# A change to a kernel

A Trainium2 kernel in raw Bass for eight cores. Each change is traced through the code before it is run; then its result is given, and at the end why.

## The inputs

The reference program's inputs, by name, type and shape, before any split over the cores:

~~~text
L0_attn_x: float32 [2, 2048, 256]
L0_attn_Wq: float32 [256, 256]
L0_attn_bq: float32 [256]
L0_attn_Wk: float32 [256, 256]
L0_attn_bk: float32 [256]
L0_attn_Wv: float32 [256, 256]
L0_attn_bv: float32 [256]
L0_attn_Wo: float32 [256, 256]
L0_attn_bo: float32 [256]
L0_attn_W_cross: float32 [16, 16, 16]
L0_attn_shift_weights: float32 [16, 8]
L0_attn_gate: float32 [16]
L0_ffn_w1_w: float32 [1024, 256]
L0_ffn_w1_s: float32 [1024]
L0_ffn_w2_w: float32 [1024, 256]
L0_ffn_w2_s: float32 [1024]
L0_ffn_h1_w: float32 [1024, 1024]
L0_ffn_h1_s: float32 [1024]
L0_ffn_h2_w: float32 [1024, 1024]
L0_ffn_h2_s: float32 [1024]
L0_ffn_w3_w: float32 [256, 1024]
L0_ffn_w3_s: float32 [256]
L0_c: float32 [2, 256]
L0_wmod: float32 [256, 1536]
L1_attn_w_in: float32 [256, 768]
L1_attn_b_in: float32 [768]
L1_attn_sf_w: float32 [768, 3]
L1_attn_sf_b: float32 [768]
L1_attn_f_w1: float32 [3, 64]
L1_attn_f_b1: float32 [64]
L1_attn_freq1: float32 [64]
L1_attn_f_w2: float32 [64, 64]
L1_attn_f_b2: float32 [64]
L1_attn_freq2: float32 [64]
L1_attn_f_w3: float32 [64, 64]
L1_attn_f_b3: float32 [64]
L1_attn_freq3: float32 [64]
L1_attn_f_wout: float32 [64, 256]
L1_attn_filt_bias: float32 [256]
L1_attn_w_out: float32 [256, 256]
L1_attn_b_out: float32 [256]
L1_ffn_wqkv: float32 [2, 256, 1536]
L1_ffn_q_scale: float32 [2, 64]
L1_ffn_k_scale: float32 [2, 64]
L1_ffn_wo: float32 [2, 512, 256]
L1_ffn_ln_g: float32 [2, 256]
L1_ffn_ln_b: float32 [2, 256]
L1_ffn_w1: float32 [2, 256, 1364]
L1_ffn_b1: float32 [2, 1364]
L1_ffn_w2: float32 [2, 682, 256]
L1_ffn_b2: float32 [2, 256]
L1_c: float32 [2, 256]
L1_wmod: float32 [256, 1536]
~~~

## The kernel

This version passes the check below. Parts that the changes do not touch are left out, as marked.

~~~python
import itertools
from contextlib import ExitStack
import numpy as np
import concourse.bass as bass
from concourse import mybir
from concourse.alu_op_type import AluOpType as ALU
F32 = mybir.dt.float32
F32R = mybir.dt.float32r
BF16 = mybir.dt.bfloat16
ACT = mybir.ActivationFunctionType
AX_X = mybir.AxisListType.X
CORES = 8
NB = 2
SPLIT = CORES // NB
P = 128
D = 256
DC = D // P
S = 2048
# ... lines 19 to 22 left out
BIG = 2.0 ** 100
# ... lines 24 to 26 left out
ENDS = [sum(ROWS[:k + 1]) for k in range(SPLIT)]
# ... lines 28 to 57 left out
PI2_HI = float(np.float32(6.28125))
PI2_LO = float(TWO_PI - 6.28125)
ROUND = 1.5 * 2.0 ** 23
PI_IN = float(np.nextafter(np.float32(np.pi), np.float32(0)))
BELOW, ABOVE = 0, 1
HALF = P // 2
# ... lines 64 to 74 left out
def wait(eng, sem, count):
    if count > 0:
        eng.wait_ge(sem, count)
class Core:
    def __init__(self, nc, stack, io):
        self.nc, self.io, self.stack = nc, io, stack
        sb = lambda n, sh, d=F32: stack.enter_context(nc.sbuf_tensor(n, sh, d))
        self.X = sb("X", [P, DC, S])
        self.ones = sb("ones", [P, P])
        self.ident = sb("ident", [P, P])
        self.lower = sb("lower", [P, P], BF16)
        self.lower2 = sb("lower2", [P, 2, P], BF16)
        self.above2 = sb("above2", [P, 2, P], BF16)
        self.below2 = sb("below2", [P, 2, P], BF16)
# ... lines 89 to 92 left out
        self.PS = stack.enter_context(nc.psum_tensor("PS", [P, 8, 512], F32))
# ... lines 94 to 96 left out
        self.o_dram = dram("o_dram", [NH0, HD0 + 1, S])
        self.recip_dram = dram("recip_dram", [NH0, S])
# ... lines 99 to 102 left out
class Weights:
    def __init__(self, core, stack, tag, arrays):
        self.loaded = core.sem(tag + "loaded")
        self.buf, self.moves = {}, []
        for name, shape, sources in arrays:
            buf = stack.enter_context(core.nc.sbuf_tensor(tag + name, shape, F32))
# ... lines 109 to 120 left out
    for at in cols:
# ... lines 122 to 126 left out
def setup(core, H, weights, wm, wm_in):
# ... lines 128 to 132 left out
    net_in, decay_in, zeroed, net_ps, arg_s, sin_s, tap_ps, taps_s, spread_s, kpad_out = (
        core.sem("ft_" + n) for n in "net_in decay_in zeroed net_ps arg sin tap_ps taps spread kpad_out".split())
# ... lines 135 to 137 left out
    with ExitStack() as st:
        sb = lambda n, s, d=F32: st.enter_context(nc.sbuf_tensor(n, s, d))
# ... lines 140 to 151 left out
        with nc.Block() as block:
# ... lines 153 to 166 left out
            def _(pool):
                nc.gpsimd.memset(taps[:], 0.0).then_inc(zeroed, 1)
                nc.gpsimd.memset(core.eps[:], EPS)
                nc.gpsimd.memset(core.ones[:], 1.0 / D)
                nc.gpsimd.memset(core.ident[:], 0.0)
                nc.gpsimd.memset(core.lower[:], 0.0)
                nc.gpsimd.memset(core.lower2[:], 0.0)
                nc.gpsimd.memset(core.above2[:], 0.0)
                nc.gpsimd.memset(core.below2[:], 0.0)
# ... lines 176 to 178 left out
                nc.gpsimd.affine_select(out=core.ident[:], in_=core.ident[:], compare_op=ALU.not_equal, fill=1.0,
                                        base=0, pattern=eye, channel_multiplier=1)
                nc.gpsimd.affine_select(out=core.lower[:], in_=core.lower[:], compare_op=ALU.not_equal, fill=-BIG,
                                        base=0, pattern=eye, channel_multiplier=1)
                nc.gpsimd.affine_select(out=core.mask[:, BELOW], in_=core.mask[:, BELOW], compare_op=ALU.is_ge, fill=1.0,
                                        base=0, pattern=[[1, P]], channel_multiplier=-1)
                nc.gpsimd.affine_select(out=core.mask[:, ABOVE], in_=core.mask[:, ABOVE], compare_op=ALU.is_ge, fill=1.0,
                                        base=0, pattern=[[-1, P]], channel_multiplier=1).then_inc(picked, 1)
                for tile in range(2):
                    rows = slice(HALF * tile, HALF * (tile + 1))
                    pool.wait_ge(picked, 1 + tile)
                    for part in range(2):
                        nc.gpsimd.affine_select(out=core.lower2[rows, part], in_=core.lower2[rows, part], compare_op=ALU.not_equal,
                                                fill=-BIG, base=HALF * part, pattern=eye, channel_multiplier=1)
                        nc.gpsimd.affine_select(out=core.below2[rows, part], in_=core.below2[rows, part], compare_op=ALU.is_ge,
                                                fill=1.0, base=-HALF * part, pattern=[[1, P]], channel_multiplier=-1)
                        op = nc.gpsimd.affine_select(out=core.above2[rows, part], in_=core.above2[rows, part], compare_op=ALU.is_ge,
                                                     fill=1.0, base=HALF * part, pattern=[[-1, P]], channel_multiplier=1)
# ... lines 197 to 312 left out
class Norm:
    def __init__(self, core, st, tag, n, T, src, dst, scale, bias, ring=4):
        self.core, self.n, self.T, self.src, self.dst, self.scale, self.bias, self.ring = core, n, T, src, dst, scale, bias, ring
        self.mean, self.centred, self.squared, self.var, self.logged, self.rstd, self.normed, self.done = (
            core.sem(f"{tag}_{x}") for x in ("mean", "centred", "squared", "var", "logged", "rstd", "normed", "done"))
        sb = lambda name, sh: st.enter_context(core.nc.sbuf_tensor(f"{tag}_{name}", sh, F32))
# ... lines 319 to 326 left out
    def means(self, pe, u):
        wait(pe, self.centred, u - self.ring + 1)
        for c in range(DC):
            mm = self.core.nc.tensor.matmul(self.mean_bank(u), self.core.ones[:], self.src(c, u), start=(c == 0), stop=(c == DC - 1))
        mm.then_inc(self.mean, 1)
    def variances(self, pe, u):
        pe.wait_ge(self.squared, u + 1)
        wait(pe, self.logged, u - self.ring + 1)
        for c in range(DC):
            mm = self.core.nc.tensor.matmul(self.var_bank(u), self.core.ones[:], self.sq[u % 2][:, c], start=(c == 0), stop=(c == DC - 1))
        mm.then_inc(self.var, 1)
    def centre(self, dve, u):
        dve.wait_ge(self.mean, u + 1)
        wait(dve, self.done, u - 3)
# ... lines 341 to 343 left out
    def scale_shift(self, dve, u):
# ... lines 345 to 352 left out
        op.then_inc(self.done, 1)
# ... lines 354 to 364 left out
def layernorm(core, tag, n, T, src, dst, scale, bias, ahead, sync_work=None, pool_work=None, vector_work=None):
    nc = core.nc
    LAG = 2
    with ExitStack() as st:
        norm = Norm(core, st, tag, n, T, src, dst, scale, bias)
        with nc.Block() as block:
# ... lines 371 to 392 left out
            def _(dve):
                pipeline(lambda u: norm.centre(dve, u), lambda u: norm.scale_shift(dve, u))
                if vector_work:
                    dve.wait_ge(norm.done, n)
# ... lines 397 to 411 left out
NH0 = 16
HD0 = D // NH0
HPC = P // HD0
MS0 = HD0 // 2
NBLK = S // P
# ... lines 417 to 421 left out
PAD_ROW = 3 * HD0
STK = PAD_ROW + 1
AUG = STK + N_PARTS
RING = 4
NPT = 3
PAIRS = NBLK // 2
assert AUG <= HALF
# ... lines 429 to 437 left out
class Stacks:
    def __init__(self, core, st):
        sb = lambda n, sh: st.enter_context(core.nc.sbuf_tensor("a0s_" + n, sh, F32R))
        self.core = core
        self.QS, self.KS = [sb("QS0", [P, S])], [sb("KS0", [P, S // 2])]
# ... lines 443 to 445 left out
    def more(self, st):
        sb = lambda n, sh: st.enter_context(self.core.nc.sbuf_tensor("a0s_" + n, sh, F32R))
        self.QS += [sb(f"QS{p}", [P, S]) for p in range(1, RING)]
        self.KS += [sb(f"KS{p}", [P, S // 2]) for p in range(1, RING)]
    def load(self, queue, h, half, done, first=0, end=S):
        at, rows = HALF * half, slice(h * HD0, (h + 1) * HD0)
        by_parity = lambda ap: ap.rearrange("r (e two c) -> two r e c", two=2, c=P)[half]
        spread = lambda ap: ap.rearrange("r (e c) -> r e c", c=P)
        q, k = self.core.qk_parts[0], self.core.qk_parts[1]
        qs, ks = self.QS[h % RING], self.KS[h % RING]
        n, blocks = end - first, slice(first // 2, end // 2)
        queue.dma_start(qs[at:at + 2 * HD0, first:end].bitcast(F32),
                        q[HI:HI + 1, rows, first:end].broadcast_to([2, HD0, n])).then_inc(done, 16)
        for copy, part in enumerate((HI, LO, HI)):
            queue.dma_start(spread(ks[at + copy * HD0:at + (copy + 1) * HD0, blocks].bitcast(F32)),
                            by_parity(k[part, rows, first:end])).then_inc(done, 16)
        queue.dma_start(qs[at + 2 * HD0:at + 3 * HD0, first:end].bitcast(F32), q[LO, rows, first:end]).then_inc(done, 16)
# ... lines 463 to 473 stand in the diff
    sig, mixed, bank_full, bank_read, k_hi, q_hi, filled, pad_in, pad_cut, bias_s = (
        core.sem("a0p_" + n) for n in names.split())
    parts_out = [core.sem(f"a0p_parts_out{b}") for b in range(2)]
    h_hi, h_lo, w_hi, w_lo = (core.sem("a0p_" + n) for n in "h_hi h_lo w_hi w_lo".split())
    QW, KW_, VW = range(3)
    KI, VI, MI, QI = range(4)
    ITEMS = [(u, x) for u in range(ALL.n) for x in ((KI, VI, MI, QI) if u == 0 else (KI, VI, QI))]
    AT = {item: n for n, item in enumerate(ITEMS)}
    RINGS = 4
    def bank(item, k):
        return PS[:, 2 * (AT[item] % RINGS) + k]
# ... lines 485 to 491 stand in the diff
        Hh, Hl = ([sb(f"H_{x}{b}", [P, DC, T0], F32R) for b in range(2)] for x in ("hi", "lo"))
        Wh, Wl = (sb(f"w_{x}", [P, 3, DC, D], F32R) for x in ("hi", "lo"))
        parts = [sb(f"parts{b}", [P, 2, N_PARTS, DC, T0], F32R) for b in range(2)]
        with nc.Block() as block:
            @block.sync
            def _(sp):
                sp.dma_start(pad[:], io["pad_keys"]).then_inc(pad_in, 16)
                for u in range(ALL.n):
                    for w, x in ((1, KI), (0, QI)):
                        sp.wait_ge(bank_read, AT[u, x] + 1)
                        for part in range(N_PARTS):
                            dst = core.qk_parts[w, part].rearrange("(c p) s -> p c s", p=P)[:, :, ALL.at(u)]
                            sp.dma_start(dst, parts[u % 2][:, w, part].bitcast(F32)).then_inc(parts_out[u % 2], 16)
                    if u == 0:
                        sp.wait_ge(pad_cut, 1)
                        sp.wait_ge(filled, 2)
                        for half in range(2):
                            stacks.constants(sp, 0, half, pad_row, one_rows)
# ... lines 510 to 519 left out
            def _(act):
# ... lines 521 to 529 left out
                nc.scalar.copy(pad_row[:], pad[:]).then_inc(pad_cut, 1)
# ... lines 531 to 552 left out
            def _(dve):
# ... lines 554 to 568 left out
                for n, (u, x) in enumerate(ITEMS):
# ... lines 570 to 578 left out
                    elif x == VI:
                        dve.wait_ge(bank_full, n + 1)
                        for j in range(2):
                            dst = VV[:, u * TB + 2 * j:u * TB + 2 * j + 2, :, 0:HD0]
                            op = nc.vector.tensor_copy(dst, bank((u, x), j).rearrange("p (k h f) -> p k h f", k=2, h=NH0))
# ... lines 584 to 597 left out
            def _(pe):
                for n, (u, x) in enumerate(ITEMS):
# ... lines 600 to 611 left out
                                nc.tensor.matmul(bank((u, x), 0)[:, k * D + c * P:k * D + (c + 1) * P], wq[:, c, chunk(k)], A[:, c],
                                                 start=True, stop=True)
                        for c in range(DC):
                            mm = nc.tensor.matmul(bank((u, x), 1)[:, c:c + 1], A[:, c], bq[:, c:c + 1], start=True, stop=True)
                    elif x == VI:
                        for j in range(TB):
                            mm = products(nc, bank((u, x), j // 2)[:, (j % 2) * D:(j % 2 + 1) * D],
                                          [(h(k, chunk(j)), w(VW, k, WHOLE)) for k in range(DC)])
                    else:
                        if x == QI and u == 0:
                            pe.wait_ge(bank_read, AT[0, MI] + 1)
                        for c in range(DC):
                            mm = products(nc, bank((u, x), c), [(w(QW if x == QI else KW_, k, chunk(c)), h(k, WHOLE)) for k in range(DC)])
# ... lines 625 to 632 stand in the diff
    m_in = [core.sem(f"a0s_m_in{b}") for b in range(2)]
    o_out = [core.sem(f"a0s_o_out{b}") for b in range(2)]
    N_IN, N_ROWS, N_MAX, N_OUT = 16 * 10, 16 * 6, 16 * 2, 16 * 4
    OB, SB, P1B = 0, 1, 5
    P1_RING = 3
    SUMS_AT = 0, 1
    def width(q, j, half):
        return P * max(0, min(4 * j + 3, (q - half) // 2) - 4 * j + 1)
    def halves(q, j):
        return sorted((half for half in range(2) if width(q, j, half)), key=lambda half: is_diag(q, j, half))
    def is_diag(q, j, half):
        return q % 2 == half and q // 8 == j
    def first_query(m, qc):
        return max(2 * m * P, qc * T0, QBLK0 * P)
    def is_diag2(m, qc):
        return m >= QBLK0 // 2 and first_query(m, qc) == 2 * m * P
    def s_width(m, qc, half):
        return (qc + 1) * T0 - first_query(m, qc) - P * half * is_diag2(m, qc)
    def first_block(g, kt):
# ... lines 652 to 657 stand in the diff
        SCORES = lambda columns, diag: columns / 2.2 + 20 + 110 * diag
        VALUES = lambda kt: max(460, sum(T0 - P * first_block(g, kt) for g in range(4)) / 2.33 + 250)
        ISSUE, SEEN, TO_VECTOR, CUT, TURN, TURNED, LEAVE, RELOAD = 30, 100, 200, 1750, 250, 3900, 590, 4000
        VECTOR_SOON, SCALAR_SOON = 1200, 900
        first = [(h, q, j, half) for h in range(NH0) for q in range(QBLK0, NBLK) for j in range(q // 8 + 1) for half in halves(q, j)]
        second = [(*s, half) for s in S2 for half in range(2)]
        third = [(h, kt) for h in range(NH0) for kt in range(NBLK)]
        at, tile, dve, act = 0.0, [0.0, 0.0], 0.0, 0.0
        read, written, freed, summed, left, placed, turns = [], [], [], {}, {}, {}, []
        n1 = n2 = n3 = 0
        out = []
        while n1 < len(first) or n2 < len(second) or n3 < len(third) or turns:
            while len(freed) < len(written) // 2:
                h, m, qc = S2[len(freed)]
                behind = PAIRS * h + m - NPT
                if behind >= 0 and behind not in summed or h and (m, qc) == SUMS_AT and PAIRS * h - 1 not in summed:
                    break
                act = max(act, written[2 * len(freed) + 1] + TO_VECTOR, summed.get(behind, 0))
                act += SCALAR(sum(s_width(m, qc, half) for half in range(2))) + 170 * is_diag2(m, qc)
                freed.append(act)
                if h and (m, qc) == SUMS_AT:
                    left[h - 1] = act = max(act, summed[PAIRS * h - 1] + TO_VECTOR) + LEAVE
# ... lines 680 to 683 left out
            if n1 < len(first):
                h, q, j, half = first[n1]
                begin = max(at, slot, tile[half])
                if h < RING:
                    ready.append((begin, 1 if dve - begin < VECTOR_SOON else 5, "p"))
                elif PAIRS * (h - RING + 1) - 1 in summed:
                    begin = max(begin, summed[PAIRS * (h - RING + 1) - 1] + RELOAD)
                    ready.append((begin, 1 if dve - begin < VECTOR_SOON else 5, "p"))
            if n2 < len(second) and second[n2][0] in placed and n2 // 2 - 2 < len(freed):
                h, m, qc, half = second[n2]
                begin = max(at, placed[h], tile[half], freed[n2 // 2 - 2] + SEEN if n2 >= 4 else 0)
                ready.append((begin, 2 if act - begin < SCALAR_SOON else 4, "s"))
            if n3 < len(third):
                h, kt = third[n3]
                last = S2_AT[h, kt // 2, 3]
                if last < len(freed) and (h == 0 or kt or h - 1 in left):
                    ready.append((max(at, freed[last] + SEEN, left[h - 1] + SEEN if h and not kt else 0, *tile), 3, "o"))
            begin, _, what = min(ready)
            if what == "t":
                h = turns.pop(0)[0]
                tile, at = [begin + TURN] * 2, begin + ISSUE
                dve = max(dve, begin + TURN + TO_VECTOR) + VECTOR(P)
                read.append(dve)
                placed[h] = dve + TURNED
                out.append((what, (h,)))
            elif what == "p":
                h, q, j, half = first[n1]
                tile[half], at = begin + SCORES(width(q, j, half), 0), begin + ISSUE
                dve = max(dve, tile[half] + TO_VECTOR) + VECTOR(width(q, j, half))
                read.append(dve)
                out.append((what, first[n1]))
                n1 += 1
                if n1 == len(first) or first[n1][0] != h:
                    dve += 250
# ... lines 718 to 724 stand in the diff
            else:
                h, kt = third[n3]
                tile = [begin + VALUES(kt)] * 2
                at = tile[0] - 50
                if kt % 2:
                    summed[PAIRS * h + kt // 2] = tile[0]
                out.append((what, third[n3]))
                n3 += 1
        return out
    ORDER = order()
    P1 = [key for what, key in ORDER if what in "pt"]
    P1_AT = {key: slot for slot, key in enumerate(P1)}
    tile_of = lambda key: 0 if len(key) == 1 else key[3]
    P1_DONE = {key: sum(tile_of(k) == tile_of(key) for k in P1[:slot + 1]) for slot, key in enumerate(P1)}
    LATE = [slot for slot, key in enumerate(P1) if len(key) > 1 and is_diag(*key[1:])]
    P1_FIRST = {h: next(key for key in P1 if key[0] == h and len(key) > 1) for h in range(NH0)}
    with ExitStack() as st:
        sb = lambda n, sh, d=F32: st.enter_context(nc.sbuf_tensor("a0s_" + n, sh, d))
        stacks.more(st)
        QS, KS = stacks.QS, stacks.KS
        VU = [sb(f"VU{p}", [P, NBLK, HD0 + 1]) for p in range(RING)]
        PT = [sb(f"PT{k}", [P, 2, S]) for k in range(NPT)]
        mx = [sb(f"mx{b}", [P, NBLK, 4]) for b in range(2)]
        neg = [sb(f"neg{b}", [P, NBLK]) for b in range(2)]
        coarse = [sb(f"coarse{b}", [P, NBLK], BF16) for b in range(2)]
# ... lines 750 to 754 left out
        with nc.Block() as block:
            spread = lambda ap: ap.rearrange("r (e c) -> r e c", c=P)
            @block.sync
            def _(sp):
                def maxima(h):
                    sp.wait_ge(m_sb, h + 1)
                    for half in range(2):
                        dst = QS[h % RING][HALF * half + STK:HALF * half + AUG, :].bitcast(F32)
                        sp.dma_start(spread(dst), mrow[h % 2][:].bitcast(F32)).then_inc(m_in[h % 2], 16)
                stacks.load(sp, 0, 0, stacks.first_in[ALL.n - 1], S - T0)
                for h in range(1, RING):
                    for half in range(2):
                        stacks.load(sp, h, half, stack_in[h % RING])
                        stacks.constants(sp, h, half, pad_row, one_rows)
                maxima(0)
                for h in range(NH0):
                    if h + 1 < NH0:
                        maxima(h + 1)
                    if h + RING < NH0:
                        sp.wait_ge(pv_done, PAIRS * (h + 1))
                        for half in range(2):
                            stacks.load(sp, h + RING, half, stack_in[h % RING])
                    sp.wait_ge(o_sb, h + 1)
# ... lines 778 to 782 left out
                for b in range(2):
                    sp.wait_ge(o_out[b], N_OUT * NH0 // 2)
            @block.gpsimd
            def _(pool):
                def unpack(h):
                    wait(pool, pv_done, PAIRS * (h - RING + 1))
                    nc.gpsimd.tensor_copy(VU[h % RING][:], VV[:, :, h, :]).then_inc(vu, 1)
                def split(h):
                    b = h % 2
                    pool.wait_ge(neg_s, h + 1)
                    if h >= 2:
                        pool.wait_ge(p1_ps[0], P1_DONE[h - 2,])
                    nc.gpsimd.tensor_copy(coarse[b][:], neg[b][:]).then_inc(coarse_s, 1)
                    pool.wait_ge(coarse_s, h + 1)
                    nc.gpsimd.tensor_copy(mparts[b][:, HI], coarse[b][:]).then_inc(part_s, 1)
# ... lines 798 to 805 stand in the diff
            def _(dve):
                for b in range(2):
                    nc.vector.memset(mx[b][:], -3e38).then_inc(mx_set, 1)
                    nc.vector.memset(mparts[b][:], 0.0).then_inc(neg_clear, 1)
                nc.vector.memset(late[:], 0.0).then_inc(mx_set, 1)
                dve.wait_ge(mx_set, 3)
                nc.vector.tensor_scalar(late[:, T0 - P:], core.mask[:, ABOVE], -BIG, None, ALU.mult).then_inc(mx_set, 1)
                dve.wait_ge(mx_set, 4)
                dve.wait_ge(neg_clear, 2)
                for slot, key in enumerate(P1):
                    h, ps = key[0], PS[:, P1B + slot % P1_RING]
                    dve.wait_ge(p1_ps[tile_of(key)], P1_DONE[key])
                    if len(key) == 1:
                        wait(dve, m_in[h % 2], N_MAX * (h // 2))
                        nc.vector.tensor_copy(mrow[h % 2][:], ps[0:N_PARTS * NBLK, 0:P]).then_inc(m_sb, 1)
                        dve.wait_ge(m_sb, h + 1)
                        dve.sem_inc(p1_read, 1)
                        continue
                    h, q, j, half = key
                    most, w = mx[h % 2][:, q, 2 * j + half:2 * j + half + 1], width(q, j, half)
                    if is_diag(q, j, half):
                        d = LATE.index(slot)
                        if d >= 2:
                            dve.wait_ge(p1_read, LATE[d - 2] + 1)
                        nc.vector.tensor_tensor_reduce(masked[d % 2][:, 0:w], ps[:, 0:w], late[:, T0 - w:], 1.0, -3e38, ALU.add, ALU.max,
                                                       most).then_inc(p1_read, 1)
                    else:
                        nc.vector.tensor_reduce(most, ps[:, 0:w], AX_X, ALU.max).then_inc(p1_read, 1)
                    if q == NBLK - 1 and j == 1 and half == halves(q, j)[-1]:
                        dve.wait_ge(p1_read, slot + 1)
                        wait(dve, part_s, 2 * (h - 1))
                        nc.vector.tensor_reduce(neg[h % 2][:], mx[h % 2][:], AX_X, ALU.max, negate=True).then_inc(neg_s, 1)
                        dve.wait_ge(neg_s, h + 1)
            @block.scalar
            def _(act):
                stacks.load(act, 0, 1, stacks.first_in[ALL.n - 1], S - T0)
                nc.scalar.preload_act_table_set("exp_and_others")
                def sums(h):
                    act.wait_ge(pv_done, PAIRS * (h + 1))
                    wait(act, o_out[h % 2], N_OUT * (h // 2))
                    nc.scalar.copy(O[h % 2][:], PS[:, OB]).then_inc(o_sb, 1)
                for x, (h, m, qc) in enumerate(S2):
                    for half in range(2):
                        act.wait_ge(s_ps[half], x + 1)
                    wait(act, pv_done, PAIRS * h + m - NPT + 1)
                    lo, at, pt = first_query(m, qc), SB + 2 * (x % 2), PT[(PAIRS * h + m) % NPT]
                    if is_diag2(m, qc):
                        nc.scalar.activation(pt[:, 0, lo:(qc + 1) * T0], PS[:, at, lo - qc * T0:T0], ACT.Exp)
                        lo += P
                        nc.scalar.activation(pt[:, 1, lo:(qc + 1) * T0], PS[:, at + 1, lo - qc * T0:T0], ACT.Exp).then_inc(exp_done, 1)
                    else:
                        nc.scalar.activation(pt[:, :, lo:(qc + 1) * T0], PS[:, at:at + 2, lo - qc * T0:T0], ACT.Exp).then_inc(exp_done, 1)
                    if h and (m, qc) == SUMS_AT:
                        sums(h - 1)
                sums(NH0 - 1)
            @block.tensor
            def _(pe):
                tile = lambda half, k: slice(HALF * half, HALF * half + k)
                def pass1(h, q, j, half):
                    key = h, q, j, half
                    slot = P1_AT[key]
                    if key == P1_FIRST[h]:
                        pe.wait_ge(rows_in[h % RING], N_ROWS)
                    if h == 0:
                        if q % TB == 0 or key == P1_FIRST[h]:
                            pe.wait_ge(stacks.first_in[q // TB], N_IN)
                    elif key == P1_FIRST[h]:
                        pe.wait_ge(stack_in[h % RING], N_IN * (h // RING + (h % RING > 0)))
                    wait(pe, p1_read, slot - P1_RING + 1)
                    ps, w = PS[:, P1B + slot % P1_RING], width(q, j, half)
                    nc.tensor.matmul(ps[:, 0:w], QS[h % RING][tile(half, STK), q * P:(q + 1) * P],
                                     KS[h % RING][tile(half, STK), j * T0:j * T0 + w],
                                     start=True, stop=True).then_inc(p1_ps[half], 1)
                def turn(h):
                    slot = P1_AT[h,]
                    wait(pe, p1_read, slot - P1_RING + 1)
                    pe.wait_ge(part_s, 2 * (h + 1))
                    nc.tensor.transpose(PS[:, P1B + slot % P1_RING, 0:P], mparts[h % 2][:].rearrange("p a q -> p (a q)"),
                                        core.ident[:]).then_inc(p1_ps[0], 1)
                def pass2(h, m, qc, half):
                    x = S2_AT[h, m, qc]
# ... lines 887 to 902 stand in the diff
                    if kt == 0:
# ... lines 904 to 909 stand in the diff
                        if i0 == NBLK // 4:
                            continue
                        mm = nc.tensor.matmul(PS[32 * g:32 * g + HD0 + 1, OB, i0 * P:T0], VU[h % RING][:, kt],
                                              probs[:, g, i0:], start=(kt == 0), stop=(kt >= ends),
                                              skip_group_check=(kt > ends))
                    if half == 1:
                        mm.then_inc(pv_done, 1)
                for what, key in ORDER:
                    {"p": pass1, "t": turn, "s": pass2, "o": values}[what](*key)
def attn0_out(core, wm, wm_in):
    nc, io, PS, X = core.nc, core.io, core.PS, core.X
    T = WINDOW.w
    w_in, sums_in, recip, recip_out, gbo_s, o_ready, o_ps, o_sb, x_done = (
        core.sem("a0o_" + n) for n in "w_in sums_in recip recip_out gbo normed o_ps o_sb x_done".split())
    tile_in = [core.sem(f"a0o_tile_in{b}") for b in range(2)]
    mod_ps, mod_sb, gate_parts, mod_done = (core.sem("a0o_" + n) for n in "mod_ps mod_sb gate_parts mod_done".split())
    mod, MOD = core.mod, 4
    rows = P // NH0
    pieces = lambda ap: ap[:, WIN0:S].rearrange("h (a t) -> h a t", a=rows)
    with ExitStack() as st:
        sb = lambda n, sh, d=F32: st.enter_context(nc.sbuf_tensor("a0o_" + n, sh, d))
# ... lines 931 to 937 left out
        with nc.Block() as block:
# ... lines 939 to 957 left out
            def _(dve):
                dve.wait_ge(sums_in, 16)
                nc.vector.reciprocal(sums[:], sums[:]).then_inc(recip, 1)
                def modulation():
# ... lines 962 to 964 left out
                    for j, w in enumerate((GA, GB)):
                        nc.vector.tensor_scalar(sgn[:, j], mod[:, :, w], 0.0, 2.0, ALU.is_ge, ALU.mult).then_inc(gate_parts, 1)
# ... lines 967 to 989 left out
                def add(u):
                    dve.wait_ge(o_sb, u + 1)
# ... lines 992 to 1000 left out
            def _(pe):
# ... lines 1002 to 1004 left out
                for u in range(WINDOW.n):
                    pe.wait_ge(o_ready, 2 * (u + 1))
                    wait(pe, o_sb, u - 1)
# ... lines 1008 to 1013 left out
            def _(act):
                act.wait_ge(gbo_s, 1)
                for u in range(WINDOW.n):
# ... lines 1017 to 1021 left out
                    op.then_inc(o_sb, 1)
# ... lines 1023 to 1026 left out
        self.half, self.layer, self.o, self.n_k, self.n_out, self.source = half, layer, o, n_k, n_out, source
PAIR_, H1, H2, W3 = range(4)
HALVES = 2
RAW, CUT = 2, 3
class FfnBuffers:
    def __init__(self, core, st):
        io = core.io
        sb = lambda n, sh, d=F32: st.enter_context(core.nc.sbuf_tensor("f0_" + n, sh, d))
# ... lines 1035 to 1040 left out
        for half in range(HALVES):
# ... lines 1042 to 1050 left out
def ffn0(core, H, W):
# ... lines 1052 to 1054 left out
    scales_in, scales, w_cut, x_cut, pair_ps, tanh_s, half_s, gate_s, d_ps, gelu_s, w3_ps, x_done, done_s = (
        core.sem("f0_" + n) for n in
        "scales_in scales w_cut x_cut pair_ps tanh half gate d_ps gelu w3_ps x_done done".split())
# ... lines 1058 to 1060 left out
    for half in range(HALVES):
# ... lines 1062 to 1065 left out
    before = {PAIR_: ("H", DC), H1: (PAIR_, FC), H2: (H1, FC), W3: (H2, FC)}
# ... lines 1067 to 1077 left out
    with ExitStack() as st:
        sb = lambda n, sh, d=F32: st.enter_context(nc.sbuf_tensor("f0_" + n, sh, d))
        s1, s2, sh1, sh2, s3 = (W.scales[n] for n in "s1 s2 sh1 sh2 s3".split())
# ... lines 1081 to 1090 left out
        with nc.Block() as block:
# ... lines 1092 to 1099 left out
            def _(pe):
                def product(out, m, c, t, k0, n_k, done):
# ... lines 1102 to 1110 left out
                    return mm.then_inc(done, 1)
# ... lines 1112 to 1199 left out
    at = WINDOW.at(u)
    return slice(at.start - KEEP0, at.stop - KEEP0)
def kept(u):
    at = WINDOW.at(u)
# ... lines 1204 to 1206 left out
class Strips:
    def __init__(self, core, st):
        self.core = core
        self.n = D // STRIP
        self.buf = [st.enter_context(core.nc.sbuf_tensor(f"strip{k}", [P, STRIP, MOVES, LAGS], F32)) for k in range(STRIPS)]
# ... lines 1212 to 1221 left out
def conv_inputs(core, H, VB, X0, R, W, strips):
    nc, io, PS = core.nc, core.io, core.PS
    T = WINDOW.w
    zeroed, pj_ps, pj_sb, edge_s, tap_s, uc_s, v_s, tr_ps, rr_s, rr2_s, hist = (
        core.sem("ci_" + n) for n in "zeroed pj_ps pj_sb edge tap uc v tr_ps rr rr2 hist".split())
    chunks = [(2, 3, 4, 5) + ((0, 1) if WINDOW.at(u).start >= KEEP0 else ()) for u in range(WINDOW.n)]
    items = [(u, o) for u in range(WINDOW.n) for o in chunks[u]]
    before = [sum(len(c) for c in chunks[:u]) for u in range(WINDOW.n)]
# ... lines 1230 to 1236 left out
    for u in range(WINDOW.n):
        ready = [j for j in range(NJ) if newest(j) < WINDOW.at(u).stop and (u == 0 or newest(j) >= WINDOW.at(u).start)]
        ready.sort(key=newest)
# ... lines 1240 to 1242 left out
    with ExitStack() as st:
        sb = lambda n, sh, d=F32: st.enter_context(nc.sbuf_tensor("ci_" + n, sh, d))
        wi, bi, fb, fw, edge, valid = (W.buf[n] for n in "wi bi fb fw edge valid".split())
# ... lines 1246 to 1248 left out
        with nc.Block() as block:
# ... lines 1250 to 1254 left out
            def _(pe):
# ... lines 1256 to 1262 left out
                def turn(u):
                    pe.wait_ge(v_s, DC * (u + 1))
                    for n, (tile, windows) in enumerate(turns):
                        if tile != u:
                            continue
                        if n >= 2:
                            by = by_dve(n - 2)
                            pe.wait_ge(rr2_s if by else rr_s, sum(by_dve(m) == by for m in range(n - 1)))
# ... lines 1271 to 1347 left out
def long_conv(core, R, strips):
    nc, PS = core.nc, core.PS
    group_done, y_sb, y_out = (core.sem("lc_" + n) for n in "group_done y_sb y_out".split())
    staged = [core.sem(f"lc_staged{k}") for k in range(STRIPS)]
    freed = [core.sem(f"lc_freed{k}") for k in range(STRIPS)]
    SPS = STRIP // QUADS
    SLOTS = D // QUADS
    PARTS = 4
    PER_PART = strips.n // PARTS
    with ExitStack() as st:
        Rs = [st.enter_context(nc.sbuf_tensor(f"lc_R{k}", [P, STRIP, NJ], F32)) for k in range(STRIPS)]
        Y = st.enter_context(nc.sbuf_tensor("lc_Y", [P, SLOTS, OW], F32))
        with nc.Block() as block:
# ... lines 1361 to 1391 left out
            def _(act):
# ... lines 1393 to 1395 left out
                for g in range(strips.n):
# ... lines 1397 to 1402 left out
                    if (g + 1) % PER_PART == 0:
                        part, slots = g // PER_PART, slice((g + 1 - PER_PART) * SPS, (g + 1) * SPS)
                        act.drain().then_inc(y_sb, 1)
                        act.wait_ge(y_sb, part + 1)
# ... lines 1407 to 1409 left out
def conv_out(core, VB, X0):
    nc, io, PS, X = core.nc, core.io, core.PS, core.X
    T = CONV.w
    w_in, gbo_s, z_s, o_ps, o_sb, x_done = (core.sem("co_" + n) for n in "w_in gbo z o_ps o_sb x_done".split())
    y_in = [core.sem(f"co_y_in{b}") for b in range(2)]
    with ExitStack() as st:
        sb = lambda n, sh, d=F32: st.enter_context(nc.sbuf_tensor("co_" + n, sh, d))
# ... lines 1417 to 1421 left out
        with nc.Block() as block:
# ... lines 1423 to 1431 left out
            def _(dve):
# ... lines 1433 to 1442 left out
                for u in range(CONV.n):
                    dve.wait_ge(o_sb, u + 1)
# ... lines 1445 to 1456 left out
            def _(act):
                act.wait_ge(gbo_s, 1)
                for u in range(CONV.n):
# ... lines 1460 to 1463 left out
                    op.then_inc(o_sb, 1)
# ... lines 1465 to 1468 left out
LT = S - LOC0
# ... lines 1470 to 1516 left out
def attn1(core, layer, Y, Yn, W, tab, masks, zero_edge):
    nc, io, PS = core.nc, core.io, core.PS
    tag = f"a1{layer}_"
    pj_ps, raw_s, sqr_s, swap_ps, kss_ps, qss_ps, t1_s, t2_s, kmax, klog, krn, ksum, roped, qmax, qlog, rq_s = (
        core.sem(tag + n) for n in
        "pj_ps raw sqr swap_ps kss_ps qss_ps t1 t2 kmax klog krn ksum roped qmax qlog rq".split())
    v_ps, v_sb, s_ps, mx_s, nb_s, exp_s, rsum_s, norm_s, tr_ps, pt_s, pv_ps, o_sb, wo_ps, y_done, edge_s = (
        core.sem(tag + n) for n in
        "v_ps v_sb s_ps mx nb exp rsum norm tr_ps pt pv_ps o_sb wo_ps y_done edge".split())
# ... lines 1526 to 1528 left out
    with ExitStack() as st:
        sb = lambda n, sh, d=F32: st.enter_context(nc.sbuf_tensor(tag + n, sh, d))
        wqkv, wo, sc, pairsum, swap, headsum = (W.buf[n] for n in "wqkv wo sc pairsum swap headsum".split())
# ... lines 1532 to 1539 left out
        PTb = [sb(f"PT{k}", [P, 2, 2, P]) for k in range(4)]
# ... lines 1541 to 1544 left out
        def slots(att, prj, attend, project, after=None):
# ... lines 1546 to 1564 left out
        with nc.Block() as block:
            @block.tensor
            def _(pe):
                pe.wait_ge(W.loaded, W.all)
                def step(att, prj):
                    def attend(s):
# ... lines 1571 to 1573 left out
                        if s < att.n_units:
# ... lines 1575 to 1578 left out
                            for j in range(2):
# ... lines 1580 to 1582 left out
                                mm = nc.tensor.matmul(out, QT[rows, c, w * P:(w + 1) * P],
                                                      KT[rows, c, (w - 1) * P + ks.start:(w - 1) * P + ks.stop],
                                                      start=False, stop=True, skip_group_check=True)
                            mm.then_inc(s_ps, 1)
# ... lines 1587 to 1638 left out
                    def after(s):
# ... lines 1640 to 1644 left out
                        if g == 0:
                            wait(pe, o_sb, att.q + q // 2)
# ... lines 1647 to 1656 left out
                    if att:
                        n = len(att.queries) * P
                        pe.wait_ge(o_sb, att.q + len(att.queries))
# ... lines 1660 to 1666 left out
            def _(act):
                nc.scalar.preload_act_table_set("natural_log_exp_and_others")
                def step(att, prj):
# ... lines 1670 to 1716 left out
                    def after(s):
                        if s >= OUT_LAG + 2 and (s - OUT_LAG - 2) % 4 == 0:
# ... lines 1719 to 1722 left out
                            nc.scalar.copy(OT[:, :, w * P:(w + 1) * P], PS[:, OB].rearrange("p (c t) -> p c t", c=IC)).then_inc(o_sb, 1)
# ... lines 1724 to 1726 left out
            def _(dve):
                dve.wait_ge(W.loaded, W.all)
                def step(att, prj):
                    def attend(s):
                        if s == 0:
                            dve.wait_ge(rq_s, att.u + 1)
                        if s < att.n_units:
                            n = att.units + s
                            dve.wait_ge(s_ps, n + 1)
# ... lines 1736 to 1802 left out
def ffn1(core, layer, Y, H, W, zero_edge):
    nc, io, PS, X = core.nc, core.io, core.PS, core.X
    tag = f"f1{layer}_"
    ag_ps, gelu_s, hid_s, hid_cut, w2_ps, y_done, out_s, edge_s, h_hi, h_lo, w_hi, w_lo = (
        core.sem(tag + n) for n in "ag_ps gelu hid hid_cut w2_ps y_done out edge h_hi h_lo w_hi w_lo".split())
# ... lines 1808 to 1811 left out
    with ExitStack() as st:
        sb = lambda n, sh, d=F32: st.enter_context(nc.sbuf_tensor(tag + n, sh, d))
        w1, w2, b1, b2 = (W.buf[n] for n in "w1 w2 b1 b2".split())
# ... lines 1815 to 1931 left out
def local_layers(core):
    nc, io, mod = core.nc, core.io, core.mod
    zeroed, tab_in, pad_in, masked, edge_s = (core.sem("ll_" + n) for n in "zeroed tab_in pad_in masked edge".split())
    with ExitStack() as st:
        sb = lambda n, sh, d=F32: st.enter_context(nc.sbuf_tensor(n, sh, d))
# ... lines 1937 to 1939 left out
        pads = sb("pads", [P, LT])
# ... lines 1941 to 1947 left out
        def load(sp):
            sp.dma_start(pads[:], io["local_pads"].broadcast_to([P, LT])).then_inc(pad_in, 16)
# ... lines 1950 to 1959 left out
        def prepare(dve):
# ... lines 1961 to 1965 left out
            for k in (BELOW, ABOVE):
                nc.vector.tensor_tensor(masks[:, 1:, k * P:(k + 1) * P], windows(core.mask[:, k]),
                                        pads[:, k * P:(NW - 1 + k) * P].rearrange("p (w t) -> p w t", t=P), ALU.max).then_inc(masked, 1)
# ... lines 1969 to 1975 left out
        for layer, (src, dst) in enumerate(((Y, Z), (Z, Y))):
            tiles = FFN_TILES[layer]
            with nc.cleanup_on_exit():
                attn1(core, layer, src, dst, attn_w[layer], tab, masks, zero_edge)
                with ExitStack() as inner:
                    W = ffn1_weights(core, inner, layer)
                    H = inner.enter_context(nc.sbuf_tensor(f"H{3 + layer}", [P, DC, tiles.n * tiles.w], F32))
                    layernorm(core, f"ln{4 + layer}", tiles.n, tiles.w, lambda c, u: shifted(dst, c, tiles.at(u)),
                              lambda c, u: H[:, c, u * tiles.w:(u + 1) * tiles.w],
                              lambda c: lgb[:, layer, 0, c:c + 1], lambda c: lgb[:, layer, 1, c:c + 1], W,
                              attn_w[layer + 1].start if layer + 1 < DEPTH else None)
                    ffn1(core, layer, dst, H, W, zero_edge)
def program(nc, io):
    with ExitStack() as stack:
        core = Core(nc, stack, io)
        X, mod = core.X, core.mod
        modulated = lambda layer, w_scale, w_shift: (lambda c: mod[:, layer, w_scale, c:c + 1],
                                                     lambda c: mod[:, layer, w_shift, c:c + 1])
        def norm(tag, tiles, H, modulation, ahead):
            at = lambda buf: lambda c, u: buf[:, c, tiles.at(u)]
            layernorm(core, tag, tiles.n, tiles.w, at(X), at(H), *modulation, ahead)
        with nc.cleanup_on_exit(), nc.sbuf_tensor("wm", [P, 2, DC, 6 * D], F32) as wm:
# ... lines 1998 to 2004 stand in the diff
                    W = attn0_project_weights(core, inner)
                    H = inner.enter_context(nc.sbuf_tensor("H", [P, DC, S], F32))
                    setup(core, H, W, wm, wm_in)
                    attn0_project(core, H, VV, W, pad_row, one_rows, stacks)
                attn0_scores(core, VV, pad_row, one_rows, stacks)
            attn0_out(core, wm, wm_in)
        with nc.cleanup_on_exit():
            with ExitStack() as st:
                W = FfnBuffers(core, st)
                H = st.enter_context(nc.sbuf_tensor("H1", [P, DC, S], F32))
                norm("ln1", WINDOW, H, modulated(0, CB, SB_), W)
                ffn0(core, H, W)
        with nc.cleanup_on_exit():
            with ExitStack() as st:
                VB = st.enter_context(nc.sbuf_tensor("VB", [P, DC, S - OLDEST], F32))
                X0 = st.enter_context(nc.sbuf_tensor("X0", [P, DC, S - KEEP0], F32))
                R = st.enter_context(nc.sbuf_tensor("R", [P, D, NJ], F32))
                strips = Strips(core, st)
                with ExitStack() as inner:
                    W = conv_inputs_weights(core, inner)
                    H = inner.enter_context(nc.sbuf_tensor("H2", [P, DC, S - WIN0], F32))
# ... lines 2026 to 2035 left out
def filter_positions():
    f32 = np.float32
# ... lines 2038 to 2043 left out
def rotary_tables(end):
    f32 = np.float32
    half = np.arange(0, HD1, 2, dtype=f32)
    t = np.maximum(np.arange(LOC0, S) - (S - end), 0).astype(f32)
    angle = t[:, None] * (1 / f32(10000) ** (half / f32(HD1))).astype(f32)[None]
    base = ((half + f32(0.4 * HD1)) / f32(1.4 * HD1)).astype(f32)
    power = ((t - S // 2) / f32(P // 2)).astype(f32)
    scale = base[None] ** power[:, None]
    cos, sin = np.cos(angle), np.sin(angle)
    up = f32(LN_SCALE ** 0.5)
    tables = np.stack([cos * scale * (8 * up), sin * scale * (8 * up), cos / scale * up, sin / scale * up]).transpose(0, 2, 1)
    sign = np.array([1, -1, 1, -1], f32)[:, None, None]
    return np.tile(np.concatenate([sign * tables, tables], 1), (1, P // HD1, 1)).astype(f32)
def stretch_constants(k):
# ... lines 2058 to 2064 stand in the diff
            "tables": rotary_tables(end)}
def head_matrices():
    head = np.arange(P) // HD1
    other_half = np.arange(P) ^ (HD1 // 2)
    return {"pairsum": (head[:, None] == head[None]).astype(np.float32),
            "swap": (np.arange(P)[:, None] == other_half[None]).astype(np.float32),
            "headsum": (head[:, None] == np.arange(2)[None]).astype(np.float32)}
def layout_shared(d):
    o = {"wmod": np.stack([d["L0_wmod"], d["L1_wmod"]])}
    for n in ("Wk", "Wv", "Wo"):
        o[n.lower() + "T"] = d["L0_attn_" + n].T
    o["wq"] = d["L0_attn_Wq"]
    for n in ("bq", "bk", "bv", "bo"):
        o[n] = columns(d["L0_attn_" + n])
    cross, shift = np.zeros((DC, P, P), np.float32), np.zeros((DC, P, P), np.float32)
    for h in range(NH0):
# ... lines 2081 to 2108 left out
    w2 = np.zeros((depth, HC * P, D), np.float32)
    w2[:, :HID] = F("w2")
    o["l_w2"] = w2.reshape(depth, HC, P, D).transpose(0, 2, 1, 3)
    b1 = np.zeros((depth, 2, HC * P), np.float32)
# ... lines 2113 to 2116 left out
def layout_core(d, core):
    batch, k = divmod(core, SPLIT)
    x = np.zeros((D, S), np.float32)
# ... lines 2120 to 2122 left out
def kernel(**inputs):
# ... lines 2124 to 2134 left out
    out = np.empty((NB, S, D), np.float32)
# ... lines 2136 to 2139 left out
~~~

## The check

Each version is built for the chip and then run in the instruction-level simulator with its race detector on. The run must end, and the outputs must be finite and agree with the reference within bounds. A version can fail by a data race, a semaphore race, a deadlock, NaN or inf, wrong values, a read of memory that it has not written, or a refusal by the build. The simulator fills memory that was never written with NaN and refuses most reads of bytes that still belong to an earlier tile.

## Change 1, to the kernel above

~~~diff
--- before.py
+++ after.py
@@ -463,11 +463,11 @@
     def constants(self, queue, p, half, pad_row, one_rows):
         at = HALF * half
         spread = lambda ap: ap.rearrange("r (e c) -> r e c", c=P)
-        pads = pad_row[:].bitcast(F32).rearrange("r (e two c) -> r two e c", two=2, c=P)[:, half]
+        pads = pad_row[0:1, :].bitcast(F32).rearrange("r (e two c) -> r two e c", two=2, c=P)[:, half]
         ones, done = one_rows[:].bitcast(F32), self.rows_in[p]
         queue.dma_start(spread(self.KS[p][at + PAD_ROW:at + STK, :].bitcast(F32)), pads).then_inc(done, 16)
         queue.dma_start(self.KS[p][at + STK:at + AUG, :].bitcast(F32), ones).then_inc(done, 16)
-        queue.dma_start(self.QS[p][at + PAD_ROW:at + STK, :].bitcast(F32).rearrange("o (a c) -> o a c", a=2), ones).then_inc(done, 16)
+        queue.dma_start(self.QS[p][at + PAD_ROW:at + STK, :].bitcast(F32), pad_row[1:2, :].bitcast(F32)).then_inc(done, 16)
 def attn0_project(core, H, VV, W, pad_row, one_rows, stacks):
     nc, io, PS = core.nc, core.io, core.PS
     names = "sig mixed bank_full bank_read k_hi q_hi filled pad_in pad_cut bias_s"
@@ -485,7 +485,7 @@
     with ExitStack() as st:
         sb = lambda n, sh, d=F32: st.enter_context(nc.sbuf_tensor("a0p_" + n, sh, d))
         wq, wk, wv, bq, bk, gate, wc, wm = (W.buf[n] for n in "wq wk wv bq bk gate wc wm".split())
-        pad = sb("pad", [1, S])
+        pad = sb("pad", [2, S])
         g = sb("g", [P, DC])
         A = sb("A", [P, DC, P])
         bmix = sb("bmix", [P, DC])
@@ -625,8 +625,8 @@
                     mm.then_inc(bank_full, 1)
 def attn0_scores(core, VV, pad_row, one_rows, stacks):
     nc, io, PS = core.nc, core.io, core.PS
-    names = "neg_clear vu mx_set p1_read neg coarse part m_sb exp_done pv_done o_sb"
-    neg_clear, vu, mx_set, p1_read, neg_s, coarse_s, part_s, m_sb, exp_done, pv_done, o_sb = (
+    names = "neg_clear vu mx_set p1_read neg coarse part m_sb exp_done cleared pv_done o_sb"
+    neg_clear, vu, mx_set, p1_read, neg_s, coarse_s, part_s, m_sb, exp_done, cleared, pv_done, o_sb = (
         core.sem("a0s_" + n) for n in names.split())
     p1_ps, s_ps = ([core.sem(f"a0s_{n}{half}") for half in range(2)] for n in ("p1_ps", "s_ps"))
     stack_in, rows_in = stacks.stack_in, stacks.rows_in
@@ -652,6 +652,8 @@
         return next(i for i in range(NBLK // 4 + 1) if 4 * i + g >= max(kt, QBLK0))
     S2 = [(h, m, qc) for h in range(NH0) for m in range(PAIRS) for qc in range(4) if (qc + 1) * T0 > 2 * m * P]
     S2_AT = {key: x for x, key in enumerate(S2)}
+    DIAG2 = [key for key in S2 if is_diag2(*key[1:])]
+    N_CLEARED = {(h, m): 2 * sum(key[:2] <= (h, m) for key in DIAG2) for h in range(NH0) for m in range(PAIRS)}
     def order():
         VECTOR = lambda columns: columns / 0.96 + 150
         SCALAR = lambda columns: columns / 1.2 + 170
@@ -718,7 +720,7 @@
                     turns.append((h, dve + CUT))
             elif what == "s":
                 h, m, qc, half = second[n2]
-                tile[half], at = begin + SCORES(s_width(m, qc, half), is_diag2(m, qc)), begin + ISSUE
+                tile[half], at = begin + SCORES(s_width(m, qc, half), 0), begin + ISSUE
                 written.append(tile[half])
                 out.append((what, second[n2]))
                 n2 += 1
@@ -798,8 +800,18 @@
                     nc.gpsimd.tensor_tensor(mparts[b][:, LO], neg[b][:], coarse[b][:], ALU.subtract).then_inc(part_s, 1)
                 for h in range(RING):
                     unpack(h)
+                def clear_late(h, m, qc):
+                    pool.wait_ge(exp_done, S2_AT[h, m, qc] + 1)
+                    for half in range(2):
+                        x = PT[(PAIRS * h + m) % NPT][:, half, (2 * m + half) * P:(2 * m + half + 1) * P]
+                        nc.gpsimd.affine_select(out=x, in_=x, compare_op=ALU.is_ge, fill=0.0, base=0, pattern=[[1, P]],
+                                                channel_multiplier=-1).then_inc(cleared, 1)
+                split(0)
                 for h in range(NH0):
-                    split(h)
+                    for key in [key for key in DIAG2 if key[0] == h]:
+                        if key[1] == PAIRS // 2 and h + 1 < NH0:
+                            split(h + 1)
+                        clear_late(*key)
                     if RING <= h + 2 < NH0:
                         unpack(h + 2)
             @block.vector
@@ -887,16 +899,11 @@
                     if m == 0 and qc == 0 and half == 0:
                         pe.wait_ge(m_in[h % 2], N_MAX * (h // 2 + 1))
                     wait(pe, exp_done, x - 1)
-                    diag = is_diag2(m, qc)
                     lo = (qc + 1) * T0 - s_width(m, qc, half)
                     ps = PS[:, SB + 2 * (x % 2) + half, lo - qc * T0:T0]
-                    if diag:
-                        for part in range(2):
-                            nc.tensor.matmul(ps[:, 0:P], core.lower2[tile(half, HALF), part], core.below2[tile(half, HALF), part],
-                                             start=(part == 0), stop=True, skip_group_check=True)
                     nc.tensor.matmul(ps, KS[h % RING][tile(half, AUG), m * P:(m + 1) * P],
                                      QS[h % RING][tile(half, AUG), lo:(qc + 1) * T0],
-                                     start=not diag, stop=True, skip_group_check=diag).then_inc(s_ps[half], 1)
+                                     start=True, stop=True).then_inc(s_ps[half], 1)
                 def values(h, kt):
                     m, half = divmod(kt, 2)
                     y = PAIRS * h + m
@@ -904,6 +911,8 @@
                         pe.wait_ge(vu, h + 1)
                         wait(pe, o_sb, h)
                     pe.wait_ge(exp_done, S2_AT[h, m, 3] + 1)
+                    if half == 0:
+                        wait(pe, cleared, N_CLEARED[h, m])
                     probs = PT[y % NPT][:, half].rearrange("p (i g c) -> p g i c", g=4, c=P)
                     for g in range(4):
                         i0, ends = first_block(g, kt), 4 * first_block(g, 0) + g
@@ -1998,7 +2007,7 @@
             wm_in = core.sem("wm_in")
             with ExitStack() as st:
                 VV = st.enter_context(nc.sbuf_tensor("VV", [P, NBLK, NH0, HD0 + 1], F32))
-                pad_row = st.enter_context(nc.sbuf_tensor("pad_row", [1, S], F32R))
+                pad_row = st.enter_context(nc.sbuf_tensor("pad_row", [2, S], F32R))
                 one_rows = st.enter_context(nc.sbuf_tensor("one_rows", [AUG - STK, S // 2], F32R))
                 stacks = Stacks(core, st)
                 with ExitStack() as inner:
@@ -2058,7 +2067,7 @@
     end = ENDS[k]
     pad = np.arange(S) < S - end
     window = np.array([newest(j) for j in range(NJ)])[None] - STRIDE * np.arange(P)[:, None]
-    return {"pad_keys": np.where(pad, np.float32(-BIG), np.float32(0))[None],
+    return {"pad_keys": np.where(pad, np.float32([[-BIG], [0]]), np.float32([[0], [1]])),
             "valid": (window >= S - end).astype(np.float32),
             "edge": np.tile((np.arange(SPLIT) != k).astype(np.float32)[None], (P, 1)),
             "local_pads": pad[LOC0:].astype(np.float32)[None],
~~~

### Trace

**Step 1. The hunks.**
- `constants`: the key pad row comes from `pad_row[0:1]`, and the QS pad row from `pad_row[1:2]` instead of ones.
- `pad` and `pad_row` become [2, S]; `pad_keys` becomes a (2, S) array.
- New semaphore `cleared`; new tables `DIAG2` and `N_CLEARED`.
- `order()`: the cost of a diagonal score loses its 110.
- Pool queue: `clear_late` with `affine_select` on PT; `split(h)` moves to the middle of head h-1.
- `pass2`: the two masking matmuls go; the remaining one has `start=True` (banks 1 to 4).
- `values`: for even kt, a wait on `cleared`.

**Step 2. Pad rows.** `np.where(pad, [[-BIG],[0]], [[0],[1]])` broadcasts (2,1) against (S,): row 0 is -BIG on pads and 0 elsewhere; row 1 is 0 on pads and 1 elsewhere. `sp.dma_start(pad[:], io["pad_keys"])` fills both partitions, and `nc.scalar.copy(pad_row[:], pad[:])` copies both before `pad_cut`, for which `sp` waits. The QS destination is [1, 2048] and `pad_row[1:2]` is [1, 2048]. `one_rows` still feeds KS. The declaration of `io` is left out. Growth per partition is zero, since only the partition count rises.

**Step 3. Meaning of the pad row.** A real query against a pad key gets 1·(-BIG), so exp gives 0. A pad query gets 0·(-BIG) = 0, so its maximum is an ordinary score. With the old ones row its maximum would be near -BIG, and an unmasked later real key would then give exp of about +BIG. The new row closes that: the upper triangle of a diagonal block now holds exp of an ordinary score difference. Pads lie at the front, so a pad query's causal keys are all pads and its sum is positive.

**Step 4. Does the select hit the right triangle?** PT is [key, half, query]. The pattern gives j - p, with `is_ge` keeping query ≥ key and filling 0 elsewhere. Columns are `(2m+half)*P`: for m=4, blocks 8 and 9. The exp for that pair is qc=2: half 0 writes from 1024 to 1536, half 1 from 1152. Both blocks are inside. For m=7, qc=3: blocks 14 and 15, up to 2048. Half 1's block 2m is never written, and `first_block(g, kt)` skips it. A select replaces rather than multiplies, so large values do not survive. GpSimd on fp32 SBUF is legal here, as in `setup`; no PSUM is touched.

**Step 5. Removed matmuls.** No wait sat in that block; `wait(pe, exp_done, x - 1)` stays. Each half has its own bank, `SB + 2*(x%2) + half`, and `start=True` overwrites the written columns. The exp reads the same `lo` range. The row tiles 0 and 64 write different banks, which the Trainium skill demands of concurrent row tiles.

**Step 6. Ordering on PT.** `clear_late` waits `exp_done` ≥ S2_AT+1, incremented by the half 1 activation; the half 0 activation precedes it on ScalarE, whose queue the skill's PSUM page calls strict FIFO. Later exps of the same m write other columns. `values` at even kt waits for `N_CLEARED[h, m]`, twice the diagonal keys up to (h, m), and the pool clears in that same order, two increments each. Kt odd follows on the PE queue. Reuse of the slot: ACT waits `pv_done` for y-3, which follows `cleared`. The chain is closed. Only Pool increments `cleared`.

**Step 7. Pool neighbours.** Adjacent selects touch different bytes, and `split` keeps its `coarse_s` wait, which answers the skill's warning about Q7 cores. m == 4 occurs once per head in `DIAG2`, so every head from 1 to 15 is split once, and `split(0)` is ahead of the loop.

**Step 8. Can the moved split deadlock?** Before `clear_late(h,4,2)`, pool waits `neg_s` ≥ h+2, which needs all of pass 1 of head h+1. PE waits for that clear at `values(h, 8)`. If ORDER put (h,8) before the last "p" of head h+1, a cycle would close. The model must be run by estimate, as QBLK0 is left out; take 2.

DVE per head: 17024/0.96 + 43·150 + 283 + 250 ≈ 24.7 us. With D the end of pass 1 of h, the last "p" of h+1 can begin when slot-3 is read: 24.7 - 0.25 - 3·0.683 ≈ D+22.4 us.

ACT through (4,3): m=0..4 cost 3667+3730+3133+2707+2110 = 15347 ns. The turn begins near D+1.9, DVE finishes it near D+3.2, `placed` is near D+7.1. First scores 0.34 us, SEEN 0.1: (h,8) at the earliest near D+22.9; later heads add LEAVE 0.59.

**Step 9. Which side slips?** Half a microsecond is thin. ACT's double buffer has about 470 ns of slack (1023 - 553), while a `values` product takes about 1019 ns, two per m. A hand run after m=0 gives stalls of 172 and 300 ns. Over m=0..3 that is about 2 us, moving (h,8) to about D+24.5. The "p" side gets priority 1 once DVE's backlog falls below 1200, so its slip is about 100 ns per collision, under 1 us in all. With QBLK0=0 the DVE figure grows by 0.85 and ACT by 0.6, much the same. The last "p" thus comes first by roughly 1 us, an estimate rather than a proof.

**Step 10. Opposite direction.** `turn(h+1)` waits `part_s`, which needs clear (h,3), hence scores (h,3,1). Those are near D+18, the turn after D+26. For DVE's `part_s` wait of 2(h-1), the split two heads back suffices. `unpack(h+2)` after clear (h,7) waits `pv_done` of head h-2, long done.

**Step 11. Weighing.** Masks, counts, pad rows and PT ordering hold. The riskiest new access is the pool's in-place write on PT, closed by `wait(pe, cleared, N_CLEARED[h, m])`. What remains open is the ORDER margin behind `split(h + 1)`, which would be a deadlock if the estimate erred. The forecast is a pass.

Verdict before the run: it passes the check (chance of passing: 69 in 100).

### Result

The version passed the check. It also gave the right result on a Trainium2 chip.

## Why change 1 passed

A near version produced NaN or inf:

~~~text
NonfiniteError: dt.float32@PS_set+1408:[[4096, 128], [1, 128]]_acted has 1792 nonfinite elements, 10.9375%
~~~

From that version to this one:

~~~diff
--- before.py
+++ after.py
@@ -464,9 +464,9 @@
         at = HALF * half
         spread = lambda ap: ap.rearrange("r (e c) -> r e c", c=P)
-        pads = pad_row[:].bitcast(F32).rearrange("r (e two c) -> r two e c", two=2, c=P)[:, half]
+        pads = pad_row[0:1, :].bitcast(F32).rearrange("r (e two c) -> r two e c", two=2, c=P)[:, half]
         ones, done = one_rows[:].bitcast(F32), self.rows_in[p]
         queue.dma_start(spread(self.KS[p][at + PAD_ROW:at + STK, :].bitcast(F32)), pads).then_inc(done, 16)
         queue.dma_start(self.KS[p][at + STK:at + AUG, :].bitcast(F32), ones).then_inc(done, 16)
-        queue.dma_start(self.QS[p][at + PAD_ROW:at + STK, :].bitcast(F32).rearrange("o (a c) -> o a c", a=2), ones).then_inc(done, 16)
+        queue.dma_start(self.QS[p][at + PAD_ROW:at + STK, :].bitcast(F32), pad_row[1:2, :].bitcast(F32)).then_inc(done, 16)
 def attn0_project(core, H, VV, W, pad_row, one_rows, stacks):
     nc, io, PS = core.nc, core.io, core.PS
@@ -486,5 +486,5 @@
         sb = lambda n, sh, d=F32: st.enter_context(nc.sbuf_tensor("a0p_" + n, sh, d))
         wq, wk, wv, bq, bk, gate, wc, wm = (W.buf[n] for n in "wq wk wv bq bk gate wc wm".split())
-        pad = sb("pad", [1, S])
+        pad = sb("pad", [2, S])
         g = sb("g", [P, DC])
         A = sb("A", [P, DC, P])
@@ -2008,5 +2008,5 @@
             with ExitStack() as st:
                 VV = st.enter_context(nc.sbuf_tensor("VV", [P, NBLK, NH0, HD0 + 1], F32))
-                pad_row = st.enter_context(nc.sbuf_tensor("pad_row", [1, S], F32R))
+                pad_row = st.enter_context(nc.sbuf_tensor("pad_row", [2, S], F32R))
                 one_rows = st.enter_context(nc.sbuf_tensor("one_rows", [AUG - STK, S // 2], F32R))
                 stacks = Stacks(core, st)
@@ -2068,5 +2068,5 @@
     pad = np.arange(S) < S - end
     window = np.array([newest(j) for j in range(NJ)])[None] - STRIDE * np.arange(P)[:, None]
-    return {"pad_keys": np.where(pad, np.float32(-BIG), np.float32(0))[None],
+    return {"pad_keys": np.where(pad, np.float32([[-BIG], [0]]), np.float32([[0], [1]])),
             "valid": (window >= S - end).astype(np.float32),
             "edge": np.tile((np.arange(SPLIT) != k).astype(np.float32)[None], (P, 1)),
~~~

The easiest place to break was a diagonal block straddling the pad boundary. Without the `core.lower2`/`core.below2` matmuls, `ACT.Exp` sees raw scores there; `clear_late` selects only afterwards.

A ones row in QS gives every pad query -BIG against all its causal keys, which are pads. Its maximum is about -2^100 and its offset about +2^100. A later real key in the block carries pad value 0, so exp overflows. With `pad_row[1:2]`, 0 on pads and 1 elsewhere, a pad query takes 0·(-BIG) = 0 and an ordinary maximum.

The near version kept `ones` and failed at an activation. If 1408 counts elements, as the 4096 step suggests, 1408 = 2·512 + 384: bank 2, last 128 columns, likely half 1 of an odd m. 1792 = 16·112 (of 16384), which fits 16 pad queries against 112 real keys, or equally 112 against 16; `ROWS` is not printed, so which of the two it was is not settled. Fully padded blocks stay near 0.

The original kernel also had the ones row; its mask matmuls added -BIG there before exp, cancelling the offset.

The deciding rule, no nonfinite value on the way, comes from the check and the message. `affine_select` would replace these elements with 0.0 later; no chip run of the near version is shown.

The trace in hindsight. Step 3 decided it: the old ones row makes a pad query's maximum near -BIG, and an unmasked later real key then overflows; the near version shows just that. Recounted: 133 blocks are 17024 columns in 43 pieces; the five ScalarE terms sum to 15347; 256 columns give about 0.34 us to the first exp.

Steps 8 and 9 took QBLK0 as 2 and estimated stalls around left-out lines of `order()`; "roughly 1 us" is a guess. The pass settles that this ORDER does not deadlock, not the size of its margin. Step 11 ranked the Pool write on PT riskiest, though the pad row of step 3 is what the near run broke.

To carry over. When a mask added before an exp is replaced by a select after it, work out the exp argument for every masked element, above all padded queries whose maximum is itself a -BIG sentinel, since the overflow occurs before the select.
